# A change to a kernel

A Trainium2 kernel in raw Bass. Each change is traced through the code before it is run; then its result is given, and at the end why.

## The inputs

The reference program's inputs, by name, type and shape:

~~~text
x: float32 [1250, 1024]
src: int32 [21250]
dst: int32 [21250]
edge_weight: float32 [21250]
L0_gnn_bias: float32 [1024]
L1_gnn_rms_w: float32 [1024]
L1_gnn_W_down: float32 [1024, 256]
L1_gnn_Wl: float32 [256, 256]
L1_gnn_Wr: float32 [256, 256]
L1_gnn_att: float32 [4, 64]
L1_gnn_W_up: float32 [256, 1024]
L2_gnn_W: float32 [1024, 1024]
L2_gnn_b: float32 [1024]
L3_gnn_W_self0: float32 [1024, 1024]
L3_gnn_W_neigh0: float32 [1024, 1024]
L3_gnn_b0: float32 [1024]
L3_gnn_W_self1: float32 [1024, 1024]
L3_gnn_W_neigh1: float32 [1024, 1024]
L3_gnn_b1: float32 [1024]
~~~

## The kernel

This version passes the check below. Parts that the changes do not touch are left out, as marked.

~~~python
from contextlib import ExitStack
import concourse.bass as bass
from concourse import mybir
DT = mybir.dt
F32, F32R, BF16, I32 = DT.float32, DT.float32r, DT.bfloat16, DT.int32
ALU = mybir.AluOpType
ACT = mybir.ActivationFunctionType
AX = mybir.AxisListType
P = 128
NODES, EDGES = 1250, 21250
FEAT, HID, HEADS = 1024, 256, 4
HEAD_DIM = HID // HEADS
BLOCKS = -(-NODES // P)
ROWS = BLOCKS * P
KB = FEAT // P
HALF = 512
# ... lines 17 to 33 left out
class Memory:
    def __init__(self, nc, ctx, stage):
        self.nc, self.ctx, self.stage, self.named = nc, ctx, stage, []
    def sb(self, name, shape, dtype=F32):
        return self.ctx.enter_context(self.nc.sbuf_tensor(f"{self.stage}_{name}", shape, dtype))
    def ps(self, name, shape):
        return self.ctx.enter_context(self.nc.psum_tensor(f"{self.stage}_{name}", shape, F32))
# ... lines 41 to 43 left out
    def sems(self, name, n=2):
        return [self.sem(f"{name}{i}") for i in range(n)]
# ... lines 46 to 52 left out
def setup(nc, io, g):
    with ExitStack() as ctx:
# ... lines 55 to 61 left out
        last = m.sb("last", [P, BLOCKS])
# ... lines 63 to 74 left out
        loaded, made, ident_step = (m.sem(n) for n in "loaded made ident_step".split())
        found_ready, found_turned, most_ready, most_turned = (
            m.sem(n) for n in "found_ready found_turned most_ready most_turned".split())
        block = m.block()
        @block.sync
        def _(sp):
            for (_, dram, _), tile in zip(groups, dst_rows):
                sp.dma_start(tile[:, :], dram).then_inc(loaded, 16)
            sp.dma_start(dst_i[:, :], io["dst_cols"]).then_inc(loaded, 16)
            sp.dma_start(src_i[:, :], io["src_cols"]).then_inc(loaded, 16)
            sp.dma_start(g["weight"][:, :], io["weight_cols"]).then_inc(loaded, 16)
# ... lines 86 to 181 left out
def build_graph(nc, g, wt_hi, wt_lo):
    SLOTS = 2
    with ExitStack() as ctx:
# ... lines 185 to 196 left out
        hot_ready = m.sems("hot_ready")
        hot_free = m.sems("hot_free")
# ... lines 199 to 202 left out
        turned = m.sem("turned")
# ... lines 204 to 209 left out
        def _(sp):
            sp.sem_inc(turn_stored, 16)
# ... lines 212 to 254 left out
        def _(act):
            act.sem_inc(turn_out, 1)
            with act.Fori(0, BLOCKS) as j:
# ... lines 258 to 260 left out
                nc.scalar.activation(counts[:, :], count_ps[:, 0:ROWS], ACT.Copy,
                                     accum_out=g["degree"][:, bass.ds(j, 1)]).then_inc(counts_out, 1)
                act.wait_ge(turned, c)
                act.wait_ge(turn_stored, c16)
                nc.scalar.activation(counts_t[:, :, :], turn_ps[:, 0:ROWS].rearrange("p (b n) -> p b n", n=P),
                                     ACT.Copy).then_inc(turn_out, 1)
        @block.tensor
        def _(pe):
            pe.wait_ge(zeroed, 1)
            for u in range(SLOTS):
                pe.sem_inc(hot_free[u], 1)
            done = pe.alloc_register("build_pe")
            pe.reg_mov(done, 1)
            for j0, j1, with_weight in PARTS:
                with pe.Fori(j0, j1) as j:
# ... lines 276 to 283 left out
                    with pe.Fori(first, end) as i:
                        c = pe.snap(done)
                        for u in range(SLOTS):
                            pe.wait_ge(hot_ready[u], c)
                            for a, w in WIDTHS:
                                last = nc.tensor.matmul(count_ps[:, a:a + w], dst_hot[:, u, :],
                                                        src_hot[:, u, a:a + w], start=False, stop=False,
                                                        skip_group_check=True)
                            if with_weight:
                                for part in (dst_whi, dst_wlo):
                                    for a in (0, HALF):
                                        last = nc.tensor.matmul(weight_ps[:, a:a + HALF], part[:, u, :],
                                                                src_hot[:, u, a:a + HALF], start=False,
                                                                stop=False, skip_group_check=True)
                            last.then_inc(hot_free[u], 1)
                        pe.reg_add(done, done, 1)
                    c = pe.snap(j + 1)
                    for a, w in WIDTHS:
                        last = nc.tensor.matmul(count_ps[:, a:a + w], zero[:, 0:P], zero[:, 0:w], start=False,
                                                stop=True, skip_group_check=True)
                    last.then_inc(summed, 1)
                    pe.wait_ge(counts_out, c)
                    pe.wait_ge(turn_out, c)
                    for b in range(BLOCKS):
                        last = nc.tensor.transpose(turn_ps[:, b * P:(b + 1) * P],
                                                   counts[:, b * P:(b + 1) * P], g["ident"][:, :])
                    last.then_inc(turned, 1)
                    if with_weight:
                        pe.wait_ge(weight_out, c)
def skewed(engine, early, late):
    early(0, 0, 1)
    with engine.Fori(0, BLOCKS // 2 - 1) as i:
        n = engine.snap(i + 1)
        more = engine.snap(i + 2)
        early(i * 2 + 1, 1, n)
        late(i * 2, 0, n)
        early(i * 2 + 2, 0, more)
        late(i * 2 + 1, 1, n)
    early(BLOCKS - 1, 1, BLOCKS // 2)
    late(BLOCKS - 2, 0, BLOCKS // 2)
    late(BLOCKS - 1, 1, BLOCKS // 2)
def plain(engine, step):
    with engine.Fori(0, BLOCKS // 2) as i:
        n = engine.snap(i + 1)
        step(i * 2, 0, n)
        step(i * 2 + 1, 1, n)
def times16(engine, n):
    return 16 * n if isinstance(n, int) else engine.snap(n * 16)
def plus(engine, n, k):
    return n + k if isinstance(n, int) else engine.snap(n + k)
def rows(dram, tile):
    return dram[bass.ds(tile * P, P), :]
# ... lines 336 to 341 stand in the diff
        self.loads.append((dram, tiles, ready, free))
        return tiles, ready, free
    def store(self, name, dram):
        tiles = self.m.sb(name, [P, 2, FEAT])
# ... lines 346 to 352 stand in the diff
        def load(tile, u, n):
            for dram, tiles, ready, free in self.loads:
                sp.wait_ge(free[u], n)
                dst = tiles[:, u]
                if len(dst.shape) == 3:
                    dst = dst.rearrange("p b n -> p (b n)")
                sp.dma_start(dst.bitcast(F32), rows(dram, tile)).then_inc(ready[u], 16)
        def store(tile, u, n):
            sp.wait_ge(ready_out[u], n)
# ... lines 362 to 367 stand in the diff
            for u in range(2):
                load(i * 2 + u, u, n)
                store(i * 2 - 2 + u, u, before)
        for u in range(2):
            store(BLOCKS - 2 + u, u, BLOCKS // 2)
# ... lines 373 to 414 stand in the diff
        self.stats = m.sb("ln_stats", [P, 2, 6])
        self.mean_var = m.sb("ln_mean_var", [P, 2])
        self.rstd = m.sb("ln_rstd", [P, 1])
        self.var_ready, self.std_ready = m.sem("ln_var_ready"), m.sem("ln_std_ready")
    def root(self, act, nc, g, n):
# ... lines 420 to 422 left out
    def program(self, dve, nc, out, x, n):
        for h in range(2):
            nc.vector.bn_stats(self.stats[:, h, :], x[:, h * HALF:(h + 1) * HALF])
        dve.drain()
        nc.vector.bn_aggr(self.mean_var[:, :], self.stats[:, :, :]).then_inc(self.var_ready, 1)
        dve.wait_ge(self.std_ready, n)
        nc.vector.reciprocal(self.rstd[:, :], self.rstd[:, :])
        dve.drain()
        return nc.vector.tensor_scalar(out, x, self.mean_var[:, 0:1], self.rstd[:, :], ALU.subtract,
                                       ALU.mult)
# ... lines 433 to 442 stand in the diff
        xt_lo = m.sb("xt_lo", [P, 2, KB, P], F32R)
        norm = Norm(m) if weight_parts else None
        xt_ps = [m.ps(f"xt_ps{u}", [P, KB * P]) for u in range(2)]
# ... lines 446 to 451 stand in the diff
        y_ps_free = m.sems("y_ps_free")
        hi_kept = m.sems("hi_kept")
        block = m.block()
# ... lines 455 to 467 stand in the diff
                    last = nc.tensor.transpose(xt_ps[u][:, k * P:(k + 1) * P], x[:, u, k * P:(k + 1) * P],
                                               g["ident"][:, :])
                last.then_inc(turned[u], 1)
# ... lines 471 to 486 stand in the diff
            def keep(tile, u, n):
                early(tile, u, n)
                nc.scalar.activation(parts_out[0][:, bass.ds(tile, 1), :], x[:, u, :], ACT.Copy)\
                    .then_inc(hi_kept[u], 1)
            if norm:
                skewed(act, early, lambda tile, u, n: norm.root(act, nc, g, plus(act, tile, 1)))
            else:
# ... lines 494 to 525 stand in the diff
                    dve.drain()
                    dve.sem_inc(y_ready[u], 1)
            skewed(dve, early, late)
def graph_stage(nc, g, name, parts, y_d, weight_d, scale, kind, added_d=None, bias_d=None, x_d=None):
    with ExitStack() as ctx:
        m = Memory(nc, ctx, name)
        w = WeightSplit(m, "w", weight_d, FEAT)
        moves = Moves(m)
        counts, counts_ready, counts_free = moves.load("counts", g["counts_d"], [BLOCKS, P], F32R)
        if kind != "gcn":
            added, added_ready, added_free = moves.load("added", added_d, [FEAT])
        if kind != "hidden":
            x, x_ready, x_free = moves.load("x", x_d, [FEAT])
        y, y_ready, y_stored = moves.store("y", y_d)
        if kind == "gcn":
            bias = m.sb("bias", [P, FEAT])
            bias_ready = m.sem("bias_ready")
        mean = m.sb("mean", [P, FEAT])
        mean_hi = m.sb("mean_hi", [P, KB, P], F32R)
        mean_lo = m.sb("mean_lo", [P, KB, P], F32R)
        norm = Norm(m) if kind != "hidden" else None
        sum_ps = m.ps("sum_ps", [P, FEAT])
        turn_ps = m.ps("turn_ps", [P, KB * P])
        y_ps = [m.ps(f"y_ps{u}", [P, FEAT]) for u in range(2)]
        mean_ready = m.sem("mean_ready")
        turned = m.sem("turned")
        hi_ready = m.sem("hi_ready")
        lo_ready = m.sem("lo_ready")
        multiplied = m.sems("multiplied")
        y_ps_free = m.sems("y_ps_free")
        ready_to_relu = m.sems("ready_to_relu")
        block = m.block()
        @block.sync
# ... lines 559 to 566 stand in the diff
                whole, n16 = plus(pe, tile, 1), times16(pe, n)
                pe.wait_ge(counts_ready[u], n16)
                pe.wait_ge(mean_ready, whole)
                for a in (0, HALF):
                    terms = [(counts[:, u, k, :], part[:, k, a:a + HALF]) for part in parts
                             for k in range(BLOCKS)]
                    if kind == "gcn":
                        terms += [(g["ident_r"][:, :],
                                   part[:, bass.ds(tile, 1), a:a + HALF].rearrange("p b n -> p (b n)"))
                                  for part in parts]
                    for t, (c, r) in enumerate(terms):
                        last = nc.tensor.matmul(sum_ps[:, a:a + HALF], c, r, start=(t == 0),
                                                stop=(t == len(terms) - 1))
                last.then_inc(counts_free[u], 1)
            def turn(tile, u, n):
                whole = plus(pe, tile, 2)
                pe.wait_ge(mean_ready, whole)
                for k in range(KB):
                    last = nc.tensor.transpose(turn_ps[:, k * P:(k + 1) * P], mean[:, k * P:(k + 1) * P],
                                               g["ident"][:, :])
                last.then_inc(turned, 1)
            def multiply(tile, u, n):
# ... lines 589 to 598 stand in the diff
                turn(i * 2, 0, n)
                add_up(i * 2 + 1, 1, n)
                multiply(i * 2, 0, n)
                turn(i * 2 + 1, 1, n)
                add_up(i * 2 + 2, 0, more)
                multiply(i * 2 + 1, 1, n)
            turn(BLOCKS - 2, 0, BLOCKS // 2)
            add_up(BLOCKS - 1, 1, BLOCKS // 2)
            multiply(BLOCKS - 2, 0, BLOCKS // 2)
            turn(BLOCKS - 1, 1, BLOCKS // 2)
# ... lines 609 to 614 stand in the diff
                done = plus(act, tile, 1)
                act.wait_ge(counts_free[u], more)
                act.wait_ge(turned, done)
                nc.scalar.activation(mean[:, :], sum_ps[:, :], ACT.Copy, scale=scale[:, bass.ds(tile, 1)])\
                    .then_inc(mean_ready, 1)
            def take_turned(tile, u, n):
                more = plus(act, tile, 2)
                act.wait_ge(turned, more)
                act.wait_ge(multiplied[1 - u], n)
                nc.scalar.activation(mean_hi[:, :, :].rearrange("p b n -> p (b n)"), turn_ps[:, :], ACT.Copy)\
                    .then_inc(hi_ready, 1)
# ... lines 626 to 633 stand in the diff
            with act.Fori(0, BLOCKS // 2 - 1) as i:
                n = act.snap(i + 1)
                more = act.snap(i + 2)
                take_turned(i * 2, 0, n)
                take_mean(i * 2 + 1, 1, n)
                root(i * 2)
                take_turned(i * 2 + 1, 1, n)
                take_mean(i * 2 + 2, 0, more)
                root(i * 2 + 1)
            take_turned(BLOCKS - 2, 0, BLOCKS // 2)
            take_mean(BLOCKS - 1, 1, BLOCKS // 2)
            root(BLOCKS - 2)
            take_turned(BLOCKS - 1, 1, BLOCKS // 2)
# ... lines 647 to 659 stand in the diff
                whole = dve.snap(tile + 1)
                more = dve.snap(n + u)
                n16 = times16(dve, n)
                dve.wait_ge(hi_ready, whole)
                nc.vector.tensor_tensor(mean_lo[:, :, :].rearrange("p b n -> p (b n)"), turn_ps[:, :],
                                        mean_hi[:, :, :].rearrange("p b n -> p (b n)").bitcast(F32),
# ... lines 666 to 668 left out
                if kind == "gcn":
                    dve.wait_ge(x_ready[u], n16)
                    dve.wait_ge(multiplied[u], more)
                    nc.vector.tensor_tensor(out, y_ps[u][:, :], bias[:, :], ALU.add)\
                        .then_inc(y_ps_free[u], 1)
                    dve.drain()
                    nc.vector.scalar_tensor_tensor(out=out, in0=out, scalar=0.0, in1=x[:, u, :], op0=ALU.max,
                                                   op1=ALU.add).then_inc(x_free[u], 1)
                else:
                    dve.wait_ge(added_ready[u], n16)
                    dve.wait_ge(multiplied[u], more)
                    nc.vector.tensor_tensor(out, y_ps[u][:, :], added[:, u, :], ALU.add)\
                        .then_inc(y_ps_free[u], 1)
                    dve.drain()
                    dve.sem_inc(added_free[u], 1)
# ... lines 684 to 687 left out
                    nc.vector.tensor_tensor(out, out, x[:, u, :], ALU.add).then_inc(x_free[u], 1)
                dve.drain()
                norm.program(dve, nc, out, out, whole).then_inc(y_ready[u], 1)
            plain(dve, step)
def project_stage(nc, g, x_d, rms_d, down_d, left_d, right_d, xl_d, xr):
    with ExitStack() as ctx:
        m = Memory(nc, ctx, "project")
        rms_w = m.sb("rms_w", [P, KB])
        w = WeightSplit(m, "down", down_d, HID, scale=rms_w)
        KH = HID // P
        left = WeightSplit(m, "left", left_d, HID, blocks=KH)
        right = WeightSplit(m, "right", right_d, HID, blocks=KH)
        x = m.sb("x", [P, 2, FEAT])
        square = m.sb("square", [P, FEAT])
        rms = m.sb("rms", [P, 2])
        down = m.sb("down", [P, HID])
        xl = m.sb("xl", [P, 2, HID])
        xt_hi = m.sb("xt_hi", [P, KB, P], F32R)
        xt_lo = m.sb("xt_lo", [P, KB, P], F32R)
        dt_hi = m.sb("dt_hi", [P, KH, P], F32R)
        dt_lo = m.sb("dt_lo", [P, KH, P], F32R)
        xt_ps = m.ps("xt_ps", [P, KB * P])
        down_ps = m.ps("down_ps", [P, HID])
        dt_ps = m.ps("dt_ps", [P, HID])
        xl_ps = m.ps("xl_ps", [P, HID])
        xr_ps = m.ps("xr_ps", [P, HID])
        names = "rms_ready turned squared hi_ready lo_ready multiplied down_ready down_turned dt_hi_ready " \
                "dt_lo_ready xl_whole xl_ready xr_ready"
        s = {n: m.sem(n) for n in names.split()}
        x_ready = m.sems("x_ready")
        xl_stored = m.sems("xl_stored")
        block = m.block()
        @block.sync
        def _(sp):
            sp.dma_start(rms_w[:, :], rms_d).then_inc(s["rms_ready"], 16)
            for u in range(2):
                sp.sem_inc(xl_stored[u], 16)
                sp.dma_start(x[:, u, :], rows(x_d, u)).then_inc(x_ready[u], 16)
            w.load(sp)
            left.load(sp)
            right.load(sp)
# ... lines 729 to 731 left out
            with sp.Fori(0, BLOCKS // 2 - 1) as i:
                for u in range(2):
                    store(i * 2 + u, u)
                    sp.dma_start(x[:, u, :], rows(x_d, i * 2 + 2 + u)).then_inc(x_ready[u], 16)
            for u in range(2):
                store(BLOCKS - 2 + u, u)
            for u in range(2):
# ... lines 739 to 746 stand in the diff
                for k in range(KB):
                    last = nc.tensor.transpose(xt_ps[:, k * P:(k + 1) * P], x[:, u, k * P:(k + 1) * P],
# ... lines 749 to 755 stand in the diff
                                               g["ident"][:, :])
# ... lines 757 to 764 stand in the diff
        def _(act):
            act.wait_ge(s["rms_ready"], 16)
            for split in (w, left, right):
                split.high(act, nc)
            def step(tile, u, n):
                c = act.snap(tile + 1)
                act.wait_ge(x_ready[u], times16(act, n))
                act.wait_ge(s["turned"], c)
                nc.scalar.activation(xt_hi[:, :, :].rearrange("p b n -> p (b n)"), xt_ps[:, :], ACT.Copy)\
# ... lines 774 to 776 left out
                nc.scalar.activation(rms[:, 1:2], rms[:, 0:1], ACT.Sqrt, scale=1.0 / FEAT,
                                     bias=g["rms_eps"][:, :]).then_inc(s["squared"], 1)
                act.wait_ge(s["down_turned"], c)
                nc.scalar.activation(dt_hi[:, :, :].rearrange("p b n -> p (b n)"), dt_ps[:, :], ACT.Copy)\
                    .then_inc(s["dt_hi_ready"], 1)
                act.wait_ge(s["xl_whole"], c)
                act.wait_ge(xl_stored[u], times16(act, n))
                nc.scalar.activation(xl[:, u, :], xl_ps[:, :], ACT.Copy).then_inc(s["xl_ready"], 1)
            plain(act, step)
        @block.vector
        def _(dve):
            dve.sem_inc(s["xr_ready"], 1)
            for split in (w, left, right):
                split.low(dve, nc)
            def step(tile, u, n):
                c = dve.snap(tile + 1)
                dve.wait_ge(s["hi_ready"], c)
                nc.vector.tensor_tensor(xt_lo[:, :, :].rearrange("p b n -> p (b n)"), xt_ps[:, :],
                                        xt_hi[:, :, :].rearrange("p b n -> p (b n)").bitcast(F32),
# ... lines 796 to 799 left out
                dve.wait_ge(s["multiplied"], c)
                nc.vector.tensor_scalar(down[:, :], down_ps[:, :], rms[:, 1:2], None, ALU.mult)\
                    .then_inc(s["down_ready"], 1)
                dve.wait_ge(s["dt_hi_ready"], c)
                nc.vector.tensor_tensor(dt_lo[:, :, :].rearrange("p b n -> p (b n)"), dt_ps[:, :],
                                        dt_hi[:, :, :].rearrange("p b n -> p (b n)").bitcast(F32),
                                        ALU.subtract).then_inc(s["dt_lo_ready"], 1)
                dve.wait_ge(s["xl_whole"], c)
                nc.vector.tensor_copy(xr[:, bass.ds(tile, 1), :].rearrange("p b n -> p (b n)"), xr_ps[:, :])\
                    .then_inc(s["xr_ready"], 1)
            plain(dve, step)
def attention_stage(nc, g, att_d, dst_pairs_d, xl_d, edge_xl_d, xr, mixed_d):
    KH = HID // P
    VISITS = BLOCKS * (QUADS + 1)
    with ExitStack() as ctx:
        m = Memory(nc, ctx, "attention")
        att = m.sb("att", [P, KH])
        ones = m.sb("ones", [P, P])
        att_wide = m.sb("att_wide", [P, HEADS, P], F32R)
        att_cols = m.sb("att_cols", [P, KH, HEADS])
        dst_all = m.sb("dst_all", [P, (PAIRS + BLOCKS) * PAIR], I32)
        xr_hi = m.sb("xr_hi", [P, HID], F32R)
        xr_lo = m.sb("xr_lo", [P, HID], F32R)
        node_max = m.sb("node_max", [P, BLOCKS, HEADS])
        tile_max = m.sb("tile_max", [P, HEADS])
        zero = m.sb("zero", [P, HID + HEADS])
        inverse = m.sb("inverse", [P, HEADS])
        mixed = m.sb("mixed", [P, HID])
        index = m.sb("index", [P, BATCH_TILES], I32)
        fetched = [m.sb(f"fetched{k}", [P, HID]) for k in range(BATCH_TILES)]
# ... lines 830 to 832 left out
        got = slots("got", [P, 2, HID])
        hot_t = slots("hot_t", [P, PAIR], F32R)
        mask = slots("mask", [P, PAIR], BF16)
        scaled = slots("scaled", [P, KH * PAIR])
        bent = slots("bent", [P, KH * PAIR])
        bent_r = slots("bent_r", [P, KH * PAIR], F32R)
        back = slots("back", [P, 2, HID])
# ... lines 840 to 842 left out
        weighted = slots("weighted", [P, 2, HID + HEADS])
        message_ps = [m.ps(f"message_ps{s}", [P, KH, PAIR]) for s in range(2)]
        spread_ps = [m.ps(f"spread_ps{s}", [P, HEADS, PAIR]) for s in range(2)]
        small_ps = m.ps("small_ps", [P, 2, HEADS])
        mix_ps = m.ps("mix_ps", [P, HID + HEADS])
        score_ps = [small_ps[:, :, :], mix_ps[:, 0:2 * HEADS].rearrange("p (u h) -> p u h", h=HEADS)]
        max_ps = [spread_ps[s][:, 0, 0:2 * HEADS].rearrange("p (u h) -> p u h", h=HEADS) for s in range(2)]
        a = {n: m.sems(f"a_{n}") for n in
             "got_ready hot_ready mask_ready message_ready scaled_ready bent_ready bent_r_ready spread_ready "
             "maxed score_kept".split()}
        b = {n: m.sems(f"b_{n}") for n in
             "back_ready hot_max_ready max_spread shift_ready exp_ready pool_weighted dve_weighted "
             "mixed_in".split()}
        gathered = g["gathered"]
        edges_stored, index_ready = m.sems("edges_stored", BATCH_TILES), m.sem("index_ready")
        loaded, zeroed, wide_ready, xr_ready = (m.sem(n) for n in "loaded zeroed wide_ready xr_ready".split())
        block_mixed, block_out, mixed_stored, maxima_whole, scores_whole, passed, batches_passed = (
            m.sem(n) for n in "block_mixed block_out mixed_stored maxima_whole scores_whole passed batches_passed".split())
# ... lines 861 to 897 left out
        def hot_by_edge(dve, tiles, free, ready):
            def make(s, pair, j, n):
                dve.wait_ge(free[s], n)
                nc.vector.tensor_scalar(tiles[s][:, :], dst_all[:, bass.ds(pair * PAIR, PAIR)],
                                        g["node"][:, bass.ds(j, 1)], None, ALU.is_equal)\
                    .then_inc(ready[s], 1)
# ... lines 904 to 915 left out
        def _(sp):
            sp.dma_start(att[:, :], att_d).then_inc(loaded, 16)
            sp.dma_start(dst_all[:, :], dst_pairs_d.partition_broadcast(P)).then_inc(loaded, 16)
            sp.sem_inc(mixed_stored, 16)
            def load_pair(tiles, s, pair, ready):
                sp.dma_start(tiles[s][:, :, :], edge_xl_d[bass.ds(pair * PAIR, PAIR), :]
                             .rearrange("(u p) n -> p u n", p=P)).then_inc(ready[s], 16)
            def load(j, s, pair, n, loops, following):
                if loops:
                    sp.wait_ge(a["message_ready"][s], n)
                    sp.dma_start(got[s][:, 0, :], rows(xl_d, j)).then_inc(a["got_ready"][s], 16)
                    return
                sp.wait_ge(a["message_ready"][s], n)
                load_pair(got, s, pair, a["got_ready"])
            def store_batches(j):
# ... lines 931 to 940 left out
                sp.sem_inc(batches_passed, 1)
# ... lines 942 to 956 left out
        def _(pool):
# ... lines 958 to 961 left out
            with pool.Fori(0, stores_of(pool, BLOCKS - 1)[1]) as t:
                before16 = pool.snap(t * 16)
                copied = [pool.snap(t * BATCH_TILES + k + 1) for k in range(BATCH_TILES)]
                for k in range(BATCH_TILES):
                    pool.wait_ge(edges_stored[k], before16)
                    pool.sem_inc(passed, 1)
# ... lines 968 to 970 left out
                    pool.sem_inc(passed, 1)
# ... lines 972 to 974 left out
            def weigh(j, s, n):
                more, n16 = plus(pool, n, 1), times16(pool, n)
                pool.wait_ge(b["exp_ready"][s], more)
# ... lines 978 to 981 left out
        def _(dve):
# ... lines 983 to 991 left out
            for s in range(2):
                nc.vector.memset(back[s][:, :, :], 0.0)
                for sem in (a["maxed"], a["bent_ready"], b["shift_ready"]):
                    dve.sem_inc(sem[s], 1)
            dve.sem_inc(block_out, 1)
            dve.drain()
            dve.sem_inc(wide_ready, 1)
# ... lines 999 to 1020 left out
            dve.sem_inc(maxima_whole, 1)
            ahead_max = hot_by_edge(dve, hot_max, b["max_spread"], b["hot_max_ready"])
            def shift_and_weigh(j, s, pair, n, loops, following):
                more, n16 = dve.snap(n + 1), times16(dve, n)
                ahead_max(j, s, pair, n, loops, following)
                dve.wait_ge(b["exp_ready"][s], n)
                dve.wait_ge(b["max_spread"][s], more)
# ... lines 1028 to 1036 left out
                dve.wait_ge(b["exp_ready"][s], more)
# ... lines 1038 to 1054 left out
        def _(act):
            for s in range(2):
                for sem in (a["mask_ready"], a["score_kept"], b["exp_ready"]):
                    act.sem_inc(sem[s], 1)
            def bend(j, s, pair, n, loops, following):
                more = act.snap(n + 1)
                act.wait_ge(a["message_ready"][s], more)
                nc.scalar.activation(scaled[s][:, :], message_ps[s][:, :, :].rearrange("p k e -> p (k e)"),
                                     ACT.Copy, scale=SLOPE).then_inc(a["scaled_ready"][s], 1)
# ... lines 1064 to 1066 left out
                act.wait_ge(a["bent_ready"][s], more)
# ... lines 1068 to 1075 left out
            act.sem_inc(scores_whole, 1)
            def exponentials(j, s, pair, n, loops, following):
                more = act.snap(n + 1)
                act.wait_ge(b["mixed_in"][s], n)
                act.wait_ge(b["shift_ready"][s], more)
# ... lines 1081 to 1084 left out
        def _(pe):
            for s in range(2):
                for sem in (a["message_ready"], a["spread_ready"], b["max_spread"], b["mixed_in"]):
                    pe.sem_inc(sem[s], 1)
            pe.wait_ge(wide_ready, HEADS + 1)
            def messages(j, s, pair, n, loops, following):
                blocks, n16 = pe.snap(j + 1), times16(pe, n)
# ... lines 1092 to 1095 left out
                pe.wait_ge(xr_ready, blocks)
                for u in range(1 if loops else 2):
                    for k in range(KH):
# ... lines 1099 to 1102 left out
                for k in range(KH):
                    for part in (xr_hi, xr_lo):
                        last = nc.tensor.matmul(message_ps[s][:, k, :], part[:, k * P:(k + 1) * P],
                                                hot_t[s][:, :], start=False,
                                                stop=(k == KH - 1 and part is xr_lo),
                                                skip_group_check=True)
                last.then_inc(a["message_ready"][s], 1)
            def score(j, s, n):
                more = pe.snap(n + 1)
                pe.wait_ge(a["maxed"][s], n)
                pe.wait_ge(a["score_kept"][s], n)
                pe.wait_ge(a["mask_ready"][s], more)
# ... lines 1115 to 1119 left out
                for u in range(2):
                    for k in range(KH):
                        nc.tensor.matmul(score_ps[s][:, u, :],
                                         bent[s][:, k * PAIR + u * P:k * PAIR + (u + 1) * P],
                                         att_cols[:, k, :], start=(u == 0 and k == 0),
                                         stop=(u == 1 and k == KH - 1), skip_group_check=True)
                for h in range(HEADS):
                    k = h * HEAD_DIM // P
                    last = nc.tensor.matmul(spread_ps[s][:, h, :], att_wide[:, h, :],
                                            bent_r[s][:, k * PAIR:(k + 1) * PAIR], start=False,
                                            stop=(h % 2 == 1), skip_group_check=True)
                last.then_inc(a["spread_ready"][s], 1)
            visits(pe, early=messages, late=score)
# ... lines 1133 to 1138 left out
            def maxima(j, s, pair, n, loops, following):
# ... lines 1140 to 1142 left out
                for u in range(2):
                    last = nc.tensor.matmul(max_ps[s][:, u, :], hot_max[s][:, u * P:(u + 1) * P],
                                            node_max[:, bass.ds(j, 1), :].rearrange("p b h -> p (b h)"),
                                            start=(u == 0), stop=(u == 1), skip_group_check=True)
                last.then_inc(b["max_spread"][s], 1)
            def mix(j, s, n):
                pe.wait_ge(b["pool_weighted"][s], n)
                pe.wait_ge(b["dve_weighted"][s], n)
                for u in range(2):
                    last = nc.tensor.matmul(mix_ps[:, :], hot[s][:, u, :], weighted[s][:, u, :],
                                            start=False, stop=False, skip_group_check=True)
                last.then_inc(b["mixed_in"][s], 1)
# ... lines 1155 to 1157 left out
            visits(pe, early=maxima, late=mix, begin=begin, finish=finish)
def attention_out_stage(nc, g, mixed_d, up_d, x_d, y_d, parts):
    KH = HID // P
    with ExitStack() as ctx:
        m = Memory(nc, ctx, "attention_out")
        w = WeightSplit(m, "up", up_d, FEAT, blocks=KH)
        moves = Moves(m)
        x, x_ready, x_free = moves.load("x", x_d, [FEAT])
        mixed, mixed_ready, mixed_free = moves.load("mixed", mixed_d, [HID])
        y, y_ready, y_stored = moves.store("y", y_d)
        mt_hi = m.sb("mt_hi", [P, 2, KH, P], F32R)
        mt_lo = m.sb("mt_lo", [P, 2, KH, P], F32R)
        norm = Norm(m)
        mt_ps = [m.ps(f"mt_ps{u}", [P, HID]) for u in range(2)]
        y_ps = [m.ps(f"y_ps{u}", [P, FEAT]) for u in range(2)]
        hi_ready = m.sems("hi_ready")
        lo_ready = m.sems("lo_ready")
        multiplied = m.sems("multiplied")
        y_ps_free = m.sems("y_ps_free")
        part_ready = m.sems("part_ready")
# ... lines 1178 to 1191 stand in the diff
                    last = nc.tensor.transpose(mt_ps[u][:, k * P:(k + 1) * P],
                                               mixed[:, u, k * P:(k + 1) * P], g["ident"][:, :])
                last.then_inc(mixed_free[u], 1)
# ... lines 1195 to 1201 stand in the diff
        def _(act):
            w.high(act, nc)
            def early(tile, u, n):
                act.wait_ge(mixed_free[u], plus(act, n, 1))
                act.wait_ge(multiplied[u], n)
                nc.scalar.activation(mt_hi[:, u].rearrange("p b n -> p (b n)"), mt_ps[u][:, :], ACT.Copy)\
                    .then_inc(hi_ready[u], 1)
            def late(tile, u, n):
                norm.root(act, nc, g, plus(act, tile, 1))
                act.wait_ge(y_ready[u], n)
                nc.scalar.activation(parts[0][:, bass.ds(tile, 1), :].rearrange("p b n -> p (b n)"),
                                     y[:, u, :], ACT.Copy, scale=g["root"][:, bass.ds(tile, 1)])\
                    .then_inc(part_ready[u], 1)
# ... lines 1215 to 1224 stand in the diff
                                        mt_hi[:, u].rearrange("p b n -> p (b n)").bitcast(F32),
                                        ALU.subtract).then_inc(lo_ready[u], 1)
            def late(tile, u, n):
                more = plus(dve, n, 1)
                n16 = times16(dve, n)
                out = y[:, u, :]
                dve.wait_ge(y_stored[u], n16)
                dve.wait_ge(x_ready[u], n16)
                dve.wait_ge(multiplied[u], more)
                nc.vector.tensor_tensor(out, y_ps[u][:, :], x[:, u, :], ALU.add)\
                    .then_inc(y_ps_free[u], 1)
                dve.drain()
                dve.sem_inc(x_free[u], 1)
                norm.program(dve, nc, out, out, plus(dve, tile, 1)).then_inc(y_ready[u], 1)
                dve.drain()
                dve.wait_ge(part_ready[u], n)
                nc.vector.scalar_tensor_tensor(
                    out=parts[1][:, bass.ds(tile, 1), :].rearrange("p b n -> p (b n)"), in0=out,
                    scalar=g["root"][:, bass.ds(tile, 1)],
                    in1=parts[0][:, bass.ds(tile, 1), :].rearrange("p b n -> p (b n)").bitcast(F32),
                    op0=ALU.mult, op1=ALU.subtract)
                dve.drain()
            skewed(dve, early, late)
# ... lines 1248 to 1263 left out
def graph_layers(nc, io, out):
    def dram(name, shape):
        return nc.dram_tensor(name, shape, F32, kind="Internal").ap()
    x1_d, x2_d, x3_d = (dram(f"x{n}_d", [ROWS, FEAT]) for n in (1, 2, 3))
    self_d, hidden_d = dram("self_d", [ROWS, FEAT]), dram("hidden_d", [ROWS, FEAT])
    xl_d, mixed_d = dram("xl_d", [ROWS, HID]), dram("mixed_d", [ROWS, HID])
    edge_xl_d = dram("edge_xl_d", [STORED * P, HID])
    with ExitStack() as ctx:
        m = Memory(nc, ctx, "all")
        g = {
# ... lines 1274 to 1282 left out
            "counts_d": dram("counts_d", [ROWS, BLOCKS * P]),
            "gathered": m.sems("gathered", BATCH_TILES),
        }
        with ExitStack() as edges:
            m = Memory(nc, edges, "edges")
            g |= {
# ... lines 1289 to 1293 left out
                "weight": m.sb("weight", [P, TILES]),
# ... lines 1295 to 1301 left out
            with ExitStack() as inner:
                m = Memory(nc, inner, "first")
                wt = [m.sb(f"wt_{x}", [P, KB, FEAT], F32R) for x in ("hi", "lo")]
                build_graph(nc, g, *wt)
                degree_stage(nc, g)
                dense_stage(nc, g, "first", io["x"], x1_d, io["L0_gnn_bias"], weight_parts=wt)
            with ExitStack() as inner:
                xr = Memory(nc, inner, "heads").sb("xr", [P, BLOCKS, HID])
# ... lines 1310 to 1313 left out
        parts = [m.sb(f"parts_{x}", [P, BLOCKS, FEAT], F32R) for x in ("hi", "lo")]
        attention_out_stage(nc, g, mixed_d, io["L1_gnn_W_up"], x1_d, x2_d, parts)
        graph_stage(nc, g, "gcn", parts, x3_d, io["L2_gnn_W"], g["root"], "gcn", bias_d=io["L2_gnn_b"],
                    x_d=x2_d)
        dense_stage(nc, g, "self0", x3_d, self_d, io["L3_gnn_b0"], weight_d=io["L3_gnn_W_self0"],
# ... lines 1319 to 1362 left out
~~~

## The check

Each version is built for the chip and then run in the instruction-level simulator with its race detector on. The run must end, and the outputs must be finite and agree with the reference within bounds. A version can fail by a data race, a semaphore race, a deadlock, NaN or inf, wrong values, a read of memory that it has not written, or a refusal by the build. The simulator fills memory that was never written with NaN and refuses most reads of bytes that still belong to an earlier tile. The race detector takes semaphore waits and drains, with what follows from them, as order. Queue order serves between TensorE's matmuls and transposes, except in the row-tile case below; on another engine it does not order a compute instruction's write after an earlier compute instruction's read, whatever the distance. It also counts as data races, when nothing orders them, two engines on one PSUM bank and 32-partition quadrant, reads included; two matmuls from different row tiles of one tiling mode into one bank and quadrant; and two Pool instructions in which different Q7 cores both read or both write the same 16 partitions, the cores being counted from each operand's start partition. A wait on an engine's compute instruction covers its earlier compute instructions. Most reads of SBUF or PSUM bytes last written under another tensor's name are refused, padding included.

## Change 1, to the kernel above

~~~diff
--- before.py
+++ after.py
@@ -336,6 +336,8 @@
 class Moves:
     def __init__(self, m):
         self.m, self.loads, self.store_of = m, [], None
+    def free_when(self, tiles, free):
+        self.loads = [(d, t, ready, free if t is tiles else f) for d, t, ready, f in self.loads]
     def load(self, name, dram, shape, dtype=F32):
         tiles = self.m.sb(name, [P, 2] + shape, dtype)
         ready, free = self.m.sems(f"{name}_ready"), self.m.sems(f"{name}_free")
@@ -346,7 +348,7 @@
         ready, stored = self.m.sems(f"{name}_ready"), self.m.sems(f"{name}_stored")
         self.store_of = (dram, tiles, ready, stored)
         return tiles, ready, stored
-    def program(self, sp):
+    def program(self, sp, weight):
         dram_out, out, ready_out, stored = self.store_of
         for u in range(2):
             sp.sem_inc(stored[u], 16)
@@ -362,6 +364,7 @@
             sp.dma_start(rows(dram_out, tile), out[:, u, :]).then_inc(stored[u], 16)
         load(0, 0, 1)
         load(1, 1, 1)
+        weight.load(sp)
         with sp.Fori(1, BLOCKS // 2) as i:
             n = sp.snap(i + 1)
             before = sp.snap(i)
@@ -373,42 +376,56 @@
         for u in range(2):
             sp.wait_ge(stored[u], 16 * (BLOCKS // 2 + 1))
 class WeightSplit:
+    SLOTS = 3
     def __init__(self, m, name, dram, width, blocks=KB, scale=None):
         self.dram, self.width, self.blocks, self.scale = dram, width, blocks, scale
         self.hi = m.sb(f"{name}_hi", [P, blocks, width], F32R)
         self.lo = m.sb(f"{name}_lo", [P, blocks, width], F32R)
-        self.raw = m.sb(f"{name}_raw", [P, 2, width])
-        self.raw_ready = m.sems(f"{name}_raw_ready")
+        self.raw = m.sb(f"{name}_raw", [P, self.SLOTS, width])
+        self.raw_ready = m.sems(f"{name}_raw_ready", self.SLOTS)
         self.raw_free = m.sem(f"{name}_raw_free")
         self.hi_ready = m.sem(f"{name}_hi_ready")
     def load(self, sp):
         for k in range(self.blocks):
-            if k >= 2:
-                sp.wait_ge(self.raw_free, k - 1)
-            sp.dma_start(self.raw[:, k % 2, :], self.dram[k * P:(k + 1) * P, :])\
-                .then_inc(self.raw_ready[k % 2], 16)
+            if k >= self.SLOTS:
+                sp.wait_ge(self.raw_free, k - self.SLOTS + 1)
+            sp.dma_start(self.raw[:, k % self.SLOTS, :], self.dram[k * P:(k + 1) * P, :])\
+                .then_inc(self.raw_ready[k % self.SLOTS], 16)
     def high(self, act, nc):
         for k in range(self.blocks):
-            act.wait_ge(self.raw_ready[k % 2], 16 * (k // 2 + 1))
+            act.wait_ge(self.raw_ready[k % self.SLOTS], 16 * (k // self.SLOTS + 1))
             scale = 1.0 if self.scale is None else self.scale[:, k:k + 1]
-            nc.scalar.activation(self.hi[:, k, :], self.raw[:, k % 2, :], ACT.Copy, scale=scale)\
+            nc.scalar.activation(self.hi[:, k, :], self.raw[:, k % self.SLOTS, :], ACT.Copy, scale=scale)\
                 .then_inc(self.hi_ready, 1)
     def low(self, dve, nc):
         for k in range(self.blocks):
             dve.wait_ge(self.hi_ready, k + 1)
             scale = 1.0 if self.scale is None else self.scale[:, k:k + 1]
-            nc.vector.scalar_tensor_tensor(out=self.lo[:, k, :], in0=self.raw[:, k % 2, :], scalar=scale,
+            nc.vector.scalar_tensor_tensor(out=self.lo[:, k, :], in0=self.raw[:, k % self.SLOTS, :], scalar=scale,
                                            in1=self.hi[:, k, :].bitcast(F32), op0=ALU.mult,
                                            op1=ALU.subtract).then_inc(self.raw_free, 1)
-    def wait(self, pe):
-        pe.wait_ge(self.raw_free, self.blocks)
-def product(nc, out, hi, lo, w_hi, w_lo, blocks=KB, width=FEAT):
+    def wait(self, pe, k):
+        pe.wait_ge(self.raw_free, k + 1)
+class MadeWeight:
+    def __init__(self, hi, lo):
+        self.hi, self.lo, self.blocks = hi, lo, KB
+    def load(self, sp):
+        pass
+    def high(self, act, nc):
+        pass
+    def low(self, dve, nc):
+        pass
+    def wait(self, pe, k):
+        pass
+def product(nc, out, hi, lo, split, width=FEAT):
     step = min(width, HALF)
-    for a in range(0, width, step):
-        terms = [(x, w, k) for k in range(blocks) for x, w in ((hi, w_hi), (hi, w_lo), (lo, w_hi))]
-        for t, (x, w, k) in enumerate(terms):
-            last = nc.tensor.matmul(out[:, a:a + step], x[:, k, :], w[:, k, a:a + step], start=(t == 0),
-                                    stop=(t == len(terms) - 1))
+    for k in range(split.blocks):
+        split.wait(nc.tensor, k)
+        for t, (x, w) in enumerate(((hi, split.hi), (hi, split.lo), (lo, split.hi))):
+            for a in range(0, width, step):
+                last = nc.tensor.matmul(out[:, a:a + step], x[:, k, :], w[:, k, a:a + step],
+                                        start=(k == 0 and t == 0),
+                                        stop=(k == split.blocks - 1 and t == 2))
     return last
 class Norm:
     def __init__(self, m):
@@ -433,10 +450,11 @@
 def dense_stage(nc, g, name, x_d, y_d, bias_d, weight_d=None, weight_parts=None, parts_out=None):
     with ExitStack() as ctx:
         m = Memory(nc, ctx, name)
-        w = WeightSplit(m, "w", weight_d, FEAT) if weight_parts is None else None
-        w_hi, w_lo = (w.hi, w.lo) if w else weight_parts
+        w = MadeWeight(*weight_parts) if weight_parts else WeightSplit(m, "w", weight_d, FEAT)
         moves = Moves(m)
         x, x_ready, x_free = moves.load("x", x_d, [FEAT])
+        if weight_parts:
+            added, added_ready, added_free = moves.load("added", x_d, [FEAT])
         y, y_ready, y_stored = moves.store("y", y_d)
         bias = m.sb("bias", [P, FEAT])
         xt_hi = m.sb("xt_hi", [P, 2, KB, P], F32R)
@@ -446,6 +464,8 @@
         y_ps = [m.ps(f"y_ps{u}", [P, FEAT]) for u in range(2)]
         bias_ready = m.sem("bias_ready")
         turned = m.sems("turned")
+        if weight_parts:
+            moves.free_when(x, turned)
         hi_ready = m.sems("hi_ready")
         lo_ready = m.sems("lo_ready")
         multiplied = m.sems("multiplied")
@@ -455,13 +475,12 @@
         @block.sync
         def _(sp):
             sp.dma_start(bias[:, :], bias_d.partition_broadcast(P)).then_inc(bias_ready, 16)
-            if w:
-                w.load(sp)
-            moves.program(sp)
+            moves.program(sp, w)
         @block.tensor
         def _(pe):
             for u in range(2):
                 pe.sem_inc(multiplied[u], 1)
+                pe.sem_inc(turned[u], 1)
             def turn(tile, u, n):
                 pe.wait_ge(x_ready[u], times16(pe, n))
                 for k in range(KB):
@@ -471,16 +490,13 @@
             def multiply(tile, u, n):
                 pe.wait_ge(lo_ready[u], n)
                 pe.wait_ge(y_ps_free[u], n)
-                product(nc, y_ps[u], xt_hi[:, u], xt_lo[:, u], w_hi, w_lo).then_inc(multiplied[u], 1)
-            if w:
-                w.wait(pe)
+                product(nc, y_ps[u], xt_hi[:, u], xt_lo[:, u], w).then_inc(multiplied[u], 1)
             skewed(pe, turn, multiply)
         @block.scalar
         def _(act):
-            if w:
-                w.high(act, nc)
+            w.high(act, nc)
             def early(tile, u, n):
-                act.wait_ge(turned[u], n)
+                act.wait_ge(turned[u], plus(act, n, 1))
                 act.wait_ge(multiplied[u], n)
                 nc.scalar.activation(xt_hi[:, u].rearrange("p b n -> p (b n)"), xt_ps[u][:, :], ACT.Copy)\
                     .then_inc(hi_ready[u], 1)
@@ -494,32 +510,32 @@
                 plain(act, keep if parts_out else early)
         @block.vector
         def _(dve):
-            if w:
-                w.low(dve, nc)
             for u in range(2):
                 dve.sem_inc(y_ps_free[u], 1)
-                dve.sem_inc(x_free[u], 1)
+                dve.sem_inc(added_free[u] if norm else x_free[u], 1)
+            w.low(dve, nc)
             dve.wait_ge(bias_ready, 16)
             def early(tile, u, n):
                 dve.wait_ge(hi_ready[u], n)
                 nc.vector.tensor_tensor(xt_lo[:, u].rearrange("p b n -> p (b n)"), xt_ps[u][:, :],
                                         xt_hi[:, u].rearrange("p b n -> p (b n)").bitcast(F32),
                                         ALU.subtract).then_inc(lo_ready[u], 1)
-            def late(tile, u, n):
-                more, whole = plus(dve, n, 1), plus(dve, tile, 1)
                 if parts_out:
                     dve.wait_ge(hi_kept[u], n)
                     nc.vector.tensor_tensor(parts_out[1][:, bass.ds(tile, 1), :], x[:, u, :],
                                             parts_out[0][:, bass.ds(tile, 1), :].bitcast(F32), ALU.subtract)\
                         .then_inc(x_free[u], 1)
+            def late(tile, u, n):
+                more, whole = plus(dve, n, 1), plus(dve, tile, 1)
                 dve.wait_ge(y_stored[u], times16(dve, n))
                 dve.wait_ge(multiplied[u], more)
                 nc.vector.tensor_tensor(y[:, u, :], y_ps[u][:, :], bias[:, :], ALU.add)\
                     .then_inc(y_ps_free[u], 1)
                 if norm:
                     dve.drain()
-                    nc.vector.tensor_tensor(y[:, u, :], y[:, u, :], x[:, u, :], ALU.add)\
-                        .then_inc(x_free[u], 1)
+                    dve.wait_ge(added_ready[u], times16(dve, n))
+                    nc.vector.tensor_tensor(y[:, u, :], y[:, u, :], added[:, u, :], ALU.add)\
+                        .then_inc(added_free[u], 1)
                     dve.drain()
                     norm.program(dve, nc, y[:, u, :], y[:, u, :], whole).then_inc(y_ready[u], 1)
                 else:
@@ -559,8 +575,7 @@
         def _(sp):
             if kind == "gcn":
                 sp.dma_start(bias[:, :], bias_d.partition_broadcast(P)).then_inc(bias_ready, 16)
-            w.load(sp)
-            moves.program(sp)
+            moves.program(sp, w)
         @block.tensor
         def _(pe):
             def add_up(tile, u, n):
@@ -589,10 +604,9 @@
                 whole = plus(pe, tile, 1)
                 pe.wait_ge(lo_ready, whole)
                 pe.wait_ge(y_ps_free[u], n)
-                product(nc, y_ps[u], mean_hi, mean_lo, w.hi, w.lo).then_inc(multiplied[u], 1)
+                product(nc, y_ps[u], mean_hi, mean_lo, w).then_inc(multiplied[u], 1)
             pe.sem_inc(mean_ready, 1)
             add_up(0, 0, 1)
-            w.wait(pe)
             with pe.Fori(0, BLOCKS // 2 - 1) as i:
                 n = pe.snap(i + 1)
                 more = pe.snap(i + 2)
@@ -609,6 +623,8 @@
             multiply(BLOCKS - 1, 1, BLOCKS // 2)
         @block.scalar
         def _(act):
+            for u in range(2):
+                act.sem_inc(counts_free[u], 1)
             w.high(act, nc)
             def take_mean(tile, u, n):
                 more = plus(act, n, 1)
@@ -626,8 +642,6 @@
             def root(tile):
                 if norm:
                     norm.root(act, nc, g, plus(act, tile, 1))
-            for u in range(2):
-                act.sem_inc(counts_free[u], 1)
             act.sem_inc(turned, 1)
             act.sem_inc(multiplied[1], 1)
             take_mean(0, 0, 1)
@@ -647,13 +661,13 @@
             root(BLOCKS - 1)
         @block.vector
         def _(dve):
-            w.low(dve, nc)
             for u in range(2):
                 dve.sem_inc(y_ps_free[u], 1)
                 if kind != "gcn":
                     dve.sem_inc(added_free[u], 1)
                 if kind != "hidden":
                     dve.sem_inc(x_free[u], 1)
+            w.low(dve, nc)
             if kind == "gcn":
                 dve.wait_ge(bias_ready, 16)
             def step(tile, u, n):
@@ -739,8 +753,6 @@
                 sp.wait_ge(xl_stored[u], 16 * (BLOCKS // 2 + 1))
         @block.tensor
         def _(pe):
-            for split in (w, left, right):
-                split.wait(pe)
             def step(tile, u, n):
                 c = pe.snap(tile + 1)
                 pe.wait_ge(x_ready[u], times16(pe, n))
@@ -749,7 +761,7 @@
                                                g["ident"][:, :])
                 last.then_inc(s["turned"], 1)
                 pe.wait_ge(s["lo_ready"], c)
-                product(nc, down_ps, xt_hi, xt_lo, w.hi, w.lo, width=HID).then_inc(s["multiplied"], 1)
+                product(nc, down_ps, xt_hi, xt_lo, w, width=HID).then_inc(s["multiplied"], 1)
                 pe.wait_ge(s["down_ready"], c)
                 for k in range(KH):
                     last = nc.tensor.transpose(dt_ps[:, k * P:(k + 1) * P], down[:, k * P:(k + 1) * P],
@@ -757,8 +769,8 @@
                 last.then_inc(s["down_turned"], 1)
                 pe.wait_ge(s["dt_lo_ready"], c)
                 pe.wait_ge(s["xr_ready"], c)
-                product(nc, xl_ps, dt_hi, dt_lo, left.hi, left.lo, blocks=KH, width=HID)
-                product(nc, xr_ps, dt_hi, dt_lo, right.hi, right.lo, blocks=KH, width=HID)\
+                product(nc, xl_ps, dt_hi, dt_lo, left, width=HID)
+                product(nc, xr_ps, dt_hi, dt_lo, right, width=HID)\
                     .then_inc(s["xl_whole"], 1)
             plain(pe, step)
         @block.scalar
@@ -1178,14 +1190,12 @@
         block = m.block()
         @block.sync
         def _(sp):
-            w.load(sp)
-            moves.program(sp)
+            moves.program(sp, w)
         @block.tensor
         def _(pe):
             for u in range(2):
                 pe.sem_inc(multiplied[u], 1)
                 pe.sem_inc(mixed_free[u], 1)
-            w.wait(pe)
             def turn(tile, u, n):
                 pe.wait_ge(mixed_ready[u], times16(pe, n))
                 for k in range(KH):
@@ -1195,7 +1205,7 @@
             def multiply(tile, u, n):
                 pe.wait_ge(lo_ready[u], n)
                 pe.wait_ge(y_ps_free[u], n)
-                product(nc, y_ps[u], mt_hi[:, u], mt_lo[:, u], w.hi, w.lo, blocks=KH)\
+                product(nc, y_ps[u], mt_hi[:, u], mt_lo[:, u], w)\
                     .then_inc(multiplied[u], 1)
             skewed(pe, turn, multiply)
         @block.scalar
@@ -1215,10 +1225,10 @@
             skewed(act, early, late)
         @block.vector
         def _(dve):
-            w.low(dve, nc)
             for u in range(2):
                 dve.sem_inc(y_ps_free[u], 1)
                 dve.sem_inc(x_free[u], 1)
+            w.low(dve, nc)
             def early(tile, u, n):
                 dve.wait_ge(hi_ready[u], n)
                 nc.vector.tensor_tensor(mt_lo[:, u].rearrange("p b n -> p (b n)"), mt_ps[u][:, :],
~~~

### Trace

1. The diff, hunk by hunk.
- `Moves.free_when` swaps the free semaphore of one loaded buffer. `Moves.program(sp, weight)` issues loads of tiles 0 and 1, then `weight.load(sp)`.
- `WeightSplit`: three raw slots and three `raw_ready`; `wait` takes a block k. New `MadeWeight` has empty methods. `product` loops k outside and halves inside, with a wait per k.
- `dense_stage`: with `weight_parts`, a second buffer `added` [P,2,FEAT]; x is freed by `turned`. `turned[u]` starts at 1 and ACT waits n+1. The parts_out subtraction moves from `late` to `early`. Credits come before `w.low`.
- `graph_stage`: credits of counts_free, added_free and x_free move before the weight work; `w.wait` is gone.
- `project_stage`: the waits move into `product`.
- `attention_out_stage`: the same reordering.

2. Raw slots. With 8 blocks, slot k%3 gets k=0,3,6 / 1,4,7 / 2,5. The load of k=3 waits `raw_free` >= 1, k=4 waits 2, k=7 waits 5. Increment k+1 comes from `low` of block k, which waited `hi_ready` >= k+1, so ACT and DVE have both read the slot. ACT waits 16, 32, 48 on slot 0 for k=0,3,6, and slot 2 ends at 32 for k=5. Each slot has its own semaphore and one DMA in flight, as the Trainium skill's DMA page asks. With 2 blocks no free wait occurs. Closed by `sp.wait_ge(self.raw_free, k - self.SLOTS + 1)`.

3. Does `wait(pe, k)` cover both hi and lo? `raw_free` = k+1 is attached to the instruction that writes `lo[:, k]`, after `hi_ready` k+1 from the write of `hi[:, k]`. Both are covered. In later loop trips the value is already 8 (2 with two blocks) and the wait passes. Only DVE increments it, in order, so no other increment can meet it.

4. `product`. For FEAT the matmuls run k=0: (hi,hi) a=0, a=512; (hi,lo) both; (lo,hi) both; then k=1 and onward. Does `start` on a=512 clear the accumulation of a=0? The skill's PSUM page makes the zero region one 2 KiB bank. 512 fp32 fill one bank, and each half needed its own bank already. The start is set once per half, at k=0 and t=0, and stop once per half at k=7 (k=1 for two blocks), t=2. For width HID there is one half. The returned `last` is the final matmul; matmuls complete in order, so `multiplied` covers both banks. Per-element order of terms is unchanged, so values hold. `nc.tensor` takes the waits while `pe` ran them before; both names address the same queue, as `nc.tensor.matmul` beside `pe.wait_ge` shows.

5. Deadlock from the load order. SP now waits free[u] >= 1 for every load before any weight arrives.
- Dense, first: x uses `turned`, credited by PE at its start; `added_free` is credited by DVE before `w.low`.
- Dense, others: `x_free` by DVE before `w.low`.
- Graph: `counts_free` by ACT before `w.high`; `added_free` and `x_free` by DVE before `w.low`.
- Attention_out: `mixed_free` by PE, `x_free` by DVE before `w.low`.
After these, `weight.load` needs only ACT `high` and DVE `low`, which need only raw data. No cycle.

6. First stage, SP by hand. Load(0) waits turned[0] >= 1, added_free[0] >= 1. Trip i=1: load(2,0,2) waits turned[0] >= 2, met by the transposes of tile 0, then added_free[0] >= 2, met in DVE late(0). Late(0) needs multiply(0), which PE runs after turn(1); tile 1 is loaded. Then store(0), load(3,1,2): added_free[1] >= 2 needs multiply(1), which PE runs after turn(2); tile 2's x was issued. Trip i=2: load(4,0,3) needs late(2), after turn(3), and y_stored[0] >= 32 from store(0); both issued. Trip i=4 loads tiles 8 and 9 with n=5 in the same manner. It runs through.

7. Is `x` overwritten while someone reads it in the first stage? Readers of x: the transposes, and formerly the residual add. The add now reads `added[:, u, :]` after `added_ready[u]` >= 16n and increments `added_free[u]`. ACT reads `xt_ps`, not `x`. So `turned` covers all readers. `keep` does not run there, because `norm` sends ACT to `skewed`.

8. x_ready for tile 2 no longer implies that ACT and DVE have finished with xt_ps[0]. Does turn(2) overwrite it too early? The PE queue is turn(0), turn(1), multiply(0), turn(2). Multiply(0) waits lo_ready[0] >= 1, attached to the DVE subtraction that reads xt_ps[0], itself after hi_ready[0] from the ACT read. Turn(3) follows multiply(1) likewise, and turn(9) follows multiply(7). `pe.wait_ge(lo_ready[u], n)` closes it, for the bank rule too.

9. `turned` counts: start 1, after tile 0 it is 2. ACT with n=1 waits 2, in the last pair n=5 waits 6 and the total is 6. PE makes all increments; the first transpose cannot precede the credit. Both dense variants get credit and n+1.

10. parts_out moved to early. DVE early(tile): waits hi_ready, subtracts, then waits hi_kept[u] >= n. ACT `keep` makes hi_kept directly after hi_ready, so there is no wait on DVE between. x_free then follows the PE transposes (through turned and hi_ready), the ACT copy (through hi_kept) and this read. Indices: i*2+2 reaches 8, and the tail takes 9. parts_out[1] has no reader in the stage. Turn(2) is still held by multiply(0).

11. xt_hi and xt_lo: ACT for tile 2 waits multiplied[0] >= 2, and DVE follows hi_ready. Norm buffers: each `late` still has a drain between the previous tensor_scalar and bn_stats/bn_aggr, so mean_var and rstd are not overwritten under a read.

12. Project: turn of tile 0 may start before weights are split; it writes xt_ps, which DVE `low` and ACT `high` do not touch. The products wait their own split. The DVE splits all three before step 0, and SP issues all three loads before its loop of stores. Closed.

13. Space. The fullest graph stage with both added and x: parts 81920, w 65536, raw 12288, counts 10240, added 8192, x 8192, y 8192, mean trio 12288, norm 60: 206908 bytes against about 208 KiB. That leaves about 5,900 bytes for the outer globals, whose declarations are left out; the printed uses are two identities (512 each) and narrow columns. Dense with split weights: 81920+65536+12288+8192+8192+4096+16384 = 196608. The first stage adds 8192, while `parts` is not yet allocated. No printed line exceeds the limit; this is the residual risk. PSUM is unchanged.

14. Semaphores: one more per split and four in the first stage; few live at once outside attention, which is unchanged. `x_free` in the first stage is neither incremented nor waited on.

15. Weighing: no race, cycle or unwritten read follows from the printed lines. The riskiest new access is the early reload of x and the turn(2) it permits into xt_ps[0]; `pe.wait_ge(lo_ready[u], n)` of multiply(0), ahead in the PE queue, closes it. The forecast is that the version passes, with the tight SBUF total as the main doubt.

Verdict before the run: it passes the check (chance of passing: 85 in 100).

### Result

The version passed the check.

## Why change 1 passed

A near version deadlocked:

~~~text
DeadlockException: Deadlock detected!
simulate(): machine quiescent with 13 timeline(s) still parked — deadlock:
  Core 0: ACT waits for SP, SP waits for DVE, DVE waits for ACT.
  The program has branches, so an instruction said to be still to come may never run.
  Core 0: ACT is stuck at I-3560 (Activation, kernel.py:398): attention_out_up_raw_ready0 (Sem134) is 0 and must be >= 16. SP I-3391 (DMACopy, kernel.py:392) would add 16, but comes 4 instructions after I-3384, where SP is stuck.
[cut]
~~~

From that version to this one:

~~~diff
--- before.py
+++ after.py
@@ -511,8 +511,8 @@
         @block.vector
         def _(dve):
-            w.low(dve, nc)
             for u in range(2):
                 dve.sem_inc(y_ps_free[u], 1)
                 dve.sem_inc(added_free[u] if norm else x_free[u], 1)
+            w.low(dve, nc)
             dve.wait_ge(bias_ready, 16)
             def early(tile, u, n):
@@ -624,4 +624,6 @@
         @block.scalar
         def _(act):
+            for u in range(2):
+                act.sem_inc(counts_free[u], 1)
             w.high(act, nc)
             def take_mean(tile, u, n):
@@ -641,6 +643,4 @@
                 if norm:
                     norm.root(act, nc, g, plus(act, tile, 1))
-            for u in range(2):
-                act.sem_inc(counts_free[u], 1)
             act.sem_inc(turned, 1)
             act.sem_inc(multiplied[1], 1)
@@ -662,5 +662,4 @@
         @block.vector
         def _(dve):
-            w.low(dve, nc)
             for u in range(2):
                 dve.sem_inc(y_ps_free[u], 1)
@@ -669,4 +668,5 @@
                 if kind != "hidden":
                     dve.sem_inc(x_free[u], 1)
+            w.low(dve, nc)
             if kind == "gcn":
                 dve.wait_ge(bias_ready, 16)
@@ -1226,8 +1226,8 @@
         @block.vector
         def _(dve):
-            w.low(dve, nc)
             for u in range(2):
                 dve.sem_inc(y_ps_free[u], 1)
                 dve.sem_inc(x_free[u], 1)
+            w.low(dve, nc)
             def early(tile, u, n):
                 dve.wait_ge(hi_ready[u], n)
~~~

The place most likely to break is the new load order. `Moves.program` now issues `load(0, 0, 1)` and `load(1, 1, 1)` before `weight.load(sp)`, so SP waits for each buffer's free credit before any weight row is sent. The credit must therefore not stand behind work that needs the weights.

In `attention_out_stage` the line that keeps this right is `dve.sem_inc(x_free[u], 1)`, placed before `w.low(dve, nc)`.

The near version had `w.low(dve, nc)` first. Its message gives the circle: ACT waits for SP, SP for DVE, DVE for ACT. ACT stands at the Activation of `high`, with `attention_out_up_raw_ready0` at 0 and 16 needed; the SP DMACopy I-3391 that would add 16 comes after I-3384, where SP is stuck. The cut text does not name SP's semaphore; likely it is `x_free[0]`, whose first credit followed `w.low`. DVE waits `hi_ready` in `low`, which ACT's `high` raises.

The deciding rule comes from the code and the message: each engine's waits hold back what follows in its stream. Before the change, `w.load(sp)` ran ahead of `moves.program(sp)`, so late credits did no harm. The same reordering in `graph_stage` (also `counts_free` on ACT) and `dense_stage` guards the same circle there; no printed run shows those stages stuck.

On a chip. No chip run of this version is shown, and a pass in the simulator leaves that open.

The trace in hindsight. The forecast was right. Step 5 decided it: it lists the credits per stage and finds them all ahead of `w.high` or `w.low`, which is what the near version lacked.

Step 8's claim about the PE queue and step 6's trips recount correctly: tile 2 needs `turned[0]` >= 2 and `added_free[0]` >= 2, and trip 4 loads tiles 8 and 9 with n=5. Step 13's terms add to 206908 and 196608.

Step 13 rested on left-out declarations of the outer buffers, and step 11 on a left-out `root`. The build's acceptance settles the space doubt; the clean run settles the early reload of x for the checker.

To carry over. When data loads that wait for free credits are moved ahead of the weight loads on one DMA queue, check on every consuming engine that the first credit is issued before any wait that needs those weights.
